# A change to a kernel

A Trainium2 kernel in Tile for eight cores. Each change is traced through the code before it is run; then its result is given, and at the end why.

## The inputs

From the reference program:

~~~python
kernel_name = 'mk_perceiver_d1_seqx_r4_5c6122'
~~~

The reference program's inputs, by name, type and shape, before any split over the cores:

~~~text
x: bfloat16 [8, 64, 256]
ctx_1024: bfloat16 [8, 1601, 256]
L0_xattn_Wq: bfloat16 [256, 256]
L0_xattn_bq: bfloat16 [256]
L0_xattn_Wk: bfloat16 [256, 256]
L0_xattn_bk: bfloat16 [256]
L0_xattn_Wv: bfloat16 [256, 256]
L0_xattn_bv: bfloat16 [256]
L0_xattn_Wo: bfloat16 [256, 256]
L0_xattn_bo: bfloat16 [256]
L0_attn_key: bfloat16 [4, 512, 256]
L0_attn_value: bfloat16 [4, 512, 256]
L0_attn_in_proj_weight: bfloat16 [768, 256]
L0_attn_out_proj_weight: bfloat16 [256, 256]
L0_ffn_Wg: bfloat16 [256, 8]
L0_ffn_bg: bfloat16 [8]
L0_ffn_W1: bfloat16 [8, 256, 1024]
L0_ffn_b1: bfloat16 [8, 1024]
L0_ffn_W2: bfloat16 [8, 1024, 256]
L0_ffn_b2: bfloat16 [8, 256]
~~~

## The kernel

This version passes the check below.

~~~python
from concourse import mybir
from concourse.libnrt import PhysicalAddress, get_dma_mask_from_physical, logical_to_physical_core_id
BF = mybir.dt.bfloat16
F32 = mybir.dt.float32
ACT = mybir.ActivationFunctionType
ALU = mybir.AluOpType
AX = mybir.AxisListType
NCH = 13
GROUPS = ([0], [1, 2, 3], [4], [5, 6], [7], [8], [9, 10], [11, 12])
VGROUPS = ([0, 1], [2, 3], [4, 5], [6, 7], [8, 9], [10, 11], [12])
def input_shard_spec():
    b = (("core_a", "core_b", "hbm"), None, None)
    return {"x": b, "ctx_1024": b}
def kernel(tc, ins, outs):
    nc = tc.nc
    out = outs[0]
    with (
        tc.sbuf_pool(name="const", bufs=1) as cp,
        tc.sbuf_pool(name="big", bufs=1) as bp,
        tc.sbuf_pool(name="work", bufs=3) as wp,
        tc.psum_pool(name="ps_s", bufs=4) as ps_s,
        tc.psum_pool(name="ps_a", bufs=1) as ps_a,
        tc.psum_pool(name="ps_m", bufs=3) as ps_m,
    ):
        body(tc, nc, ins, out, cp, bp, wp, ps_s, ps_a, ps_m)
def kp_of(ch):
    return 128 if ch < 12 else 65
def body(tc, nc, ins, out, cp, bp, wp, ps_s, ps_a, ps_m):
    V, S, P, T, D = nc.vector, nc.scalar, nc.gpsimd, nc.tensor, nc.sync
    order = tc.manual_schedule(engines={T.engine, V.engine, S.engine, P.engine})
    order.__enter__()
    wz = cp.tile([128, 128], BF, name="wz")
    V.memset(wz[:], 0.0)
    bqk = cp.tile([128, 2, 256], BF, name="bqk")
    V.memset(bqk[:], 0.0)
    ident = cp.tile([128, 128], BF, name="ident")
    V.memset(ident[:], 0.0)
    ones = cp.tile([128, 128], BF, name="ones")
    V.memset(ones[:], 1.0)
    bmask = cp.tile([128, 8, 64], BF, name="bmask")
    V.memset(bmask[:], 0.25)
    eps = cp.tile([128, 1], F32, name="eps")
    V.memset(eps[:], 1e-5)
    va, va_t = {}, {}
    for sub in VGROUPS:
        t = bp.tile([128, 2, 16, 17], BF, name=f"va{sub[0]}")
        V.memset(t[:, :, :, 16:17], 1.0)
        va_t[sub[0]] = t
        for i, ch in enumerate(sub):
            va[ch] = t[:, i]
    b2 = cp.tile([128, 256], BF, name="b2")
    V.memset(b2[:], 0.0)
    b1 = cp.tile([128, 8, 128], BF, name="b1")
    V.memset(b1[:], 0.0)
    def load_t(name, ap):
        t = bp.tile([128, 2, ap.shape[0]], BF, name=name)
        D.dma_start_transpose(out=t[:], in_=ap)
        return t
    x_sb = bp.tile([64, 256], BF, name="x_sb")
    D.dma_start(out=x_sb[:], in_=ins["x"][0])
    wk = bp.tile([128, 2, 256], BF, name="wk")
    S.dma_start(out=wk[:], in_=ins["L0_xattn_Wk"].rearrange("(c p) i -> p c i", p=128))
    wq = bp.tile([128, 2, 256], BF, name="wq")
    P.dma_start(out=wq[:], in_=ins["L0_xattn_Wq"].rearrange("(c p) i -> p c i", p=128))
    P.affine_select(out=ident[:], in_=ident[:], compare_op=ALU.not_equal, fill=1.0, base=0,
                    pattern=[[-1, 128]], channel_multiplier=1)
    P.dma_start(out=bqk[0:1, 0].rearrange("o (j a d) -> o j a d", a=2, d=16), in_=ins["L0_xattn_bq"].rearrange("(o a j d) -> o j a d", o=1, a=2, d=16))
    P.dma_start(out=bqk[0:1, 1].rearrange("o (j a d) -> o j a d", a=2, d=16), in_=ins["L0_xattn_bk"].rearrange("(o a j d) -> o j a d", o=1, a=2, d=16))
    bv = cp.tile([128, 256], BF, name="bv")
    P.dma_start(out=bv[:], in_=ins["L0_xattn_bv"].rearrange("(o d) -> o d", o=1).to_broadcast([128, 256]))
    S.preload_act_table_set("natural_log_exp_and_others")
    cin = ins["ctx_1024"][0]
    ctxT = {}
    lateT = {}
    ctxT[0] = load_t("ctxT0", cin[0:512])
    wvT = load_t("wvT", ins["L0_xattn_Wv"][:, :])
    ctxT[4] = load_t("ctxT4", cin[512:1024])
    ctxT[8] = bp.tile([128, 2, 592], BF, name="ctxT8")
    D.dma_start_transpose(out=ctxT[8][:, :, 0:576], in_=cin[1024:1600])
    with nc.allow_non_contiguous_dma(reason="the last key, transposed"):
        D.dma_start(out=ctxT[8][:, :, 576:577], in_=cin[1600:1601].rearrange("o (k p) -> p k o", p=128))
    w1, w2 = [], []
    def load_expert(e):
        a = bp.tile([128, 2, 1024], BF, name=f"w1_{e}")
        D.dma_start(out=a[:], in_=ins["L0_ffn_W1"][e].rearrange("(k p) h -> p k h", p=128))
        w1.append(a)
        a = bp.tile([128, 8, 256], BF, name=f"w2_{e}")
        D.dma_start(out=a[:], in_=ins["L0_ffn_W2"][e].rearrange("(j p) d -> p j d", p=128))
        w2.append(a)
    lateT["woT"] = load_t("woT", ins["L0_xattn_Wo"][:, :])
    load_expert(0)
    wiT = load_t("wiT", ins["L0_attn_in_proj_weight"][:, :])
    load_expert(1)
    lateT["wo2T"] = load_t("wo2T", ins["L0_attn_out_proj_weight"][:, :])
    for e in range(2, 8):
        load_expert(e)
    P.affine_select(out=bmask[:], in_=bmask[:], compare_op=ALU.is_ge, fill=0.0, base=0,
                    pattern=[[-16, 8], [0, 64]], channel_multiplier=1)
    P.affine_select(out=bmask[:], in_=bmask[:], compare_op=ALU.is_ge, fill=0.0, base=15,
                    pattern=[[16, 8], [0, 64]], channel_multiplier=-1)
    state = {"first": True, "safe": False}
    chk = cp.tile([128, 2, 8], F32, name="chk")
    def bank(dtype=F32, cols=512):
        return ps_m.tile([128, cols], dtype, tag="m", name="mbank")
    def copy(eng, o, i):
        if eng is S:
            S.activation(o, i, ACT.Copy)
        else:
            eng.tensor_copy(o, i)
    def transpose_w(src, name, eng):
        dst = bp.tile([128, 2, 256], BF, name=name)
        ps = bank(BF, 512)
        pv = ps[:].rearrange("p (k c o) -> p k c o", k=2, c=2)
        for k in range(2):
            for c in range(2):
                T.transpose(pv[:, k, c], src[:, c, k * 128:(k + 1) * 128], ident[:])
        for k in range(2):
            copy(eng, dst[:, k].rearrange("p (j a d) -> p a j d", a=2, d=16), ps[:, k * 256:(k + 1) * 256].rearrange("p (a j d) -> p a j d", a=2, d=16))
        return dst
    def warm(n, dst=None):
        if state["safe"]:
            return
        if dst is None:
            ps = bank(F32, 128)
            for _ in range(n):
                T.matmul(ps[:], wz[:], wz[:], start=True, stop=True)
        else:
            for _ in range(n):
                T.matmul(dst[:, 0:128], wz[:], wz[:], start=False, stop=False, skip_group_check=True)
    def stats(xin):
        st = wp.tile([64, 6], F32, tag="st", name="st")
        V.bn_stats(st[:], xin)
        mv = wp.tile([64, 2], F32, tag="mv", name="mv")
        V.bn_aggr(mv[:], st[:])
        lv = wp.tile([64, 1], F32, tag="lv", name="lv")
        S.activation(lv[:], mv[:, 1:2], ACT.Ln, bias=eps[0:64])
        rs = wp.tile([64, 1], F32, tag="rs", name="rs")
        S.activation(rs[:], lv[:], ACT.Exp, scale=-0.5)
        xc = wp.tile([64, 256], BF, tag="xc", name="xc")
        V.tensor_scalar(xc[:], xin, mv[:, 0:1], None, op0=ALU.subtract)
        dg = wp.tile([64, 64], BF, tag="dg", name="dg")
        V.tensor_scalar(dg[:], ident[0:64, 0:64], rs[:], None, op0=ALU.mult)
        return xc, dg
    def xpose(xc_dg, name, dup=False, dst=None):
        xc, dg = xc_dg
        ps = bank(F32, 128)
        pv = ps[:].rearrange("p (k t) -> p k t", k=2)
        for k in range(2):
            T.matmul(pv[:, k], xc[:, k * 128:(k + 1) * 128], dg[:], start=True, stop=True)
        xT = bp.tile([128, 2, 64], BF, name=name)[:] if dst is None else dst
        V.tensor_copy(xT, pv)
        if not dup:
            return xT
        xd = bp.tile([128, 2, 2, 64], BF, name=name + "d")
        S.activation(xd[:], pv.unsqueeze(2).to_broadcast([128, 2, 2, 64]), ACT.Copy)
        return xT, xd
    def attend_out(a, which, wT, X, before):
        V.reciprocal(chk[:, which], a[:, :, 0, 16])
        for i in range(2):
            rows = slice(64 * i, 64 * i + 64)
            V.tensor_tensor(oz[i][rows], a[rows, :, i, 0:16], chk[rows, which].unsqueeze(2).to_broadcast([64, 8, 16]), op=ALU.mult)
        before()
        for i in range(2):
            ps = bank(F32, 64)
            T.matmul(ps[:], oz[i][:].rearrange("p j d -> p (j d)"), i2[:, 0:64], start=True, stop=True)
            copy((S, V)[i], oT[i][:, 0:64], ps[:])
        if X is None:
            X = ps_a.tile([128, 512], F32, tag="acc", name="X")
            T.matmul(X[:, 256:512], i2[:], xbo[:], start=True, stop=False, skip_group_check=True)
        for i in range(2):
            T.matmul(X[:, 256:512], oT[i][:], wT[:, i], start=False, stop=False, skip_group_check=True)
        return X
    KT, KTg = {}, {}
    def keysT(ch, k, n):
        g = min(ch // 4 * 4, 8)
        return ctxT[g][:, k, (ch - g) * 128:(ch - g) * 128 + n]
    acc = ps_a.tile([128, 8, 2, 17], F32, tag="acc", name="acc")
    def next_s():
        return ps_s.tile([128, 512], F32, tag="s", name="s")
    bkf = cp.tile([128, 2], F32, name="bkf")
    def note(chs, c, t):
        KTg[chs[0], c] = t
        for i, ch in enumerate(chs):
            KT[ch, c] = t[:, 128 * i:128 * i + kp_of(ch)]
    def g_keys2(chs):
        n = sum(kp_of(ch) for ch in chs)
        ps = bank(F32, 2 * n)
        pv = ps[:].rearrange("p (c n) -> p c n", c=2)
        for c in range(2):
            for k in range(2):
                T.matmul(pv[:, c], wkT[:, k, c * 128:(c + 1) * 128], keysT(chs[0], k, n), start=(k == 0), stop=(k == 1))
        t = bp.tile([128, 2, n], BF, name=f"KT{chs[0]}")
        V.tensor_tensor(t[:], pv, bkf[:].unsqueeze(2).to_broadcast([128, 2, n]), op=ALU.add)
        for c in range(2):
            note(chs, c, t[:, c])
    def g_keys(chs, c, eng, ps=None, wait=False):
        n = sum(kp_of(c) for c in chs)
        ps = bank() if ps is None else ps
        for k in range(2):
            T.matmul(ps[:, 0:n], wkT[:, k, c * 128:(c + 1) * 128], keysT(chs[0], k, n), start=(k == 0), stop=(k == 1))
        t = bp.tile([128, n], BF, name=f"KT{chs[0]}_{c}")
        note(chs, c, t[:])
        def evacuate():
            if eng is S:
                S.activation(t[:], ps[:, 0:n], ACT.Identity, bias=bkf[:, c:c + 1])
            else:
                V.tensor_tensor(t[:], ps[:, 0:n], bkf[:, c:c + 1].to_broadcast([128, n]), op=ALU.add)
        if wait:
            return evacuate
        evacuate()
    def g_values(sub):
        kp = kp_of(sub[0])
        m = len(sub)
        ps = bank()
        pv = ps[:].rearrange("p (j h d) -> p j h d", j=2, d=16)
        for j, ch in enumerate(sub):
            for k in range(2):
                T.matmul(ps[0:kp, j * 256:(j + 1) * 256], keysT(ch, k, kp), wvT[:, k], start=(k == 0), stop=(k == 1))
        dst = va_t[sub[0]][0:kp, 0:m, :, 0:16]
        V.tensor_tensor(dst, pv[0:kp, 0:m],
                        bv[0:kp].rearrange("p (h d) -> p h d", d=16).unsqueeze(1).to_broadcast([kp, m, 16, 16]), op=ALU.add)
    def score(ch, c, dm=None):
        kp = kp_of(ch)
        ps = next_s()
        T.matmul(ps[0:kp], KT[ch, c], qblk[c][:].rearrange("p h q -> p (h q)"), start=True, stop=(dm is None))
        if dm is not None:
            T.matmul(ps[0:kp], ones[:, 0:kp], dm[:].rearrange("p g q -> p (g q)"), start=False, stop=True)
        pt = wp.tile([128, 512], BF, tag="pt", bufs=12, name="pt")
        S.activation(pt[0:kp], ps[0:kp], ACT.Exp)
        return pt
    def score_pair(ch):
        kp = kp_of(ch)
        ps = [next_s() for _ in range(2)]
        for c in range(2):
            for i in range(2):
                rows = slice(64 * i, 64 * i + 64)
                T.matmul(ps[i][0:kp, 256 * c:256 * c + 256], KT[ch, c][rows],
                         qblk[c][rows, 4 * i:4 * i + 4].rearrange("p h q -> p (h q)"), start=True, stop=True)
        pts = []
        for i in range(2):
            pt = wp.tile([128, 512], BF, tag="pt", bufs=12, name="pt")
            S.activation(pt[0:kp], ps[i][0:kp], ACT.Exp)
            pts.append(pt)
        return pts
    def pv_pair(acc, ch, pts):
        kp = kp_of(ch)
        for i in range(2):
            for c in range(2):
                for pp in range(2):
                    g = 4 * c + 2 * i + pp
                    T.matmul(acc[:, g].rearrange("p i e -> p (i e)"), pts[i][0:kp, 256 * c + 128 * pp:256 * c + 128 * pp + 128],
                             va[ch][0:kp].rearrange("p (i j) e -> p j i e", i=2)[:, g],
                             start=False, stop=(ch == 12), skip_group_check=True)
    def pv_acc(acc, ch, c, pt):
        kp = kp_of(ch)
        for pp in range(4):
            g = c * 4 + pp
            T.matmul(acc[:, g].rearrange("p i e -> p (i e)"), pt[0:kp, pp * 128:(pp + 1) * 128],
                     va[ch][0:kp].rearrange("p (i j) e -> p j i e", i=2)[:, g],
                     start=state["first"], stop=(ch == 12), skip_group_check=True)
            state["first"] = False
    G = GROUPS
    warm(25)
    xn1 = stats(x_sb[:])
    wkT = transpose_w(wk, "wkT", V)
    wqT = transpose_w(wq, "wqT", S)
    xn1T = xpose(xn1, "xn1T")
    evac = [g_keys(G[0], c, (S, V)[c], next_s(), True) for c in range(2)]
    psb = bank(F32, 2)
    for c in range(2):
        T.matmul(psb[:, c:c + 1], bqk[:, 1, c * 128:(c + 1) * 128], ones[:, 0:1], start=True, stop=True)
    S.activation(bkf[:], psb[:], ACT.Copy)
    psq = bank(F32, 128)
    pqv = psq[:].rearrange("p (c t) -> p c t", c=2)
    for c in range(2):
        T.matmul(pqv[:, c], bqk[:, 0, c * 128:(c + 1) * 128], ones[:, 0:64], start=True, stop=False)
        for k in range(2):
            T.matmul(pqv[:, c], wqT[:, k, c * 128:(c + 1) * 128], xn1T[:, k], start=False, stop=(k == 1))
    qT = bp.tile([128, 2, 64], BF, name="qT")
    copy(S, qT[:], pqv)
    evac[0]()
    evac[1]()
    g_keys(G[1], 0, S, next_s())
    qblk = []
    for c in range(2):
        qb = bp.tile([128, 8, 64], BF, name=f"qblk{c}")
        V.tensor_tensor(qb[:], qT[:, c].unsqueeze(1).to_broadcast([128, 8, 64]), bmask[:], op=ALU.mult)
        qblk.append(qb)
    g_keys(G[1], 1, V, next_s())
    g_values([0, 1])
    xbo = bp.tile([128, 256], BF, name="xbo")
    P.dma_start(out=xbo[0:64], in_=ins["x"][0])
    P.dma_start(out=xbo[64:128], in_=ins["L0_xattn_bo"].rearrange("(o d) -> o d", o=1).to_broadcast([64, 256]))
    wg = cp.tile([128, 2, 8], BF, name="wg")
    P.dma_start(out=wg[:], in_=ins["L0_ffn_Wg"].rearrange("(c p) e -> p c e", p=128))
    bg = cp.tile([128, 8], BF, name="bg")
    P.memset(bg[:], 0.0)
    P.dma_start(out=bg[0:1], in_=ins["L0_ffn_bg"].rearrange("(o d) -> o d", o=1))
    P.dma_start(out=b1[0:8], in_=ins["L0_ffn_b1"].rearrange("e (j p) -> j e p", p=128))
    P.dma_start(out=b2[0:8], in_=ins["L0_ffn_b2"][:, :])
    pmask = cp.tile([128, 2, 64], BF, name="pmask")
    P.tensor_tensor(pmask[:], bmask[:, 0:2], bmask[:, 2:4], op=ALU.add)
    P.tensor_tensor(pmask[:], pmask[:], bmask[:, 4:6], op=ALU.add)
    P.tensor_tensor(pmask[:], pmask[:], bmask[:, 6:8], op=ALU.add)
    i2 = cp.tile([128, 128], BF, name="i2")
    P.memset(i2[:, 64:128], 0.0)
    P.tensor_tensor(i2[:, 0:64], ident[:, 0:64], ident[:, 64:128], op=ALU.add)
    wiT2 = bp.tile([128, 2, 2, 256], BF, name="wiT2")
    cmask = cp.tile([64, 2, 64], BF, name="cmask")
    P.memset(cmask[:], 0.0)
    P.affine_select(out=cmask[:], in_=cmask[:], compare_op=ALU.is_ge, fill=-1e30, base=0,
                    pattern=[[0, 2], [1, 64]], channel_multiplier=-1)
    blk8 = cp.tile([128, 8, 64], BF, name="blk8")
    P.memset(blk8[:], 0.0)
    P.affine_select(out=blk8[:], in_=blk8[:], compare_op=ALU.not_equal, fill=1.0, base=0,
                    pattern=[[-1, 8], [0, 64]], channel_multiplier=1)
    sel8 = cp.tile([128, 8, 128], BF, name="sel8")
    P.memset(sel8[:], 0.0)
    P.affine_select(out=sel8[:], in_=sel8[:], compare_op=ALU.not_equal, fill=1.0, base=0,
                    pattern=[[-1, 8], [0, 128]], channel_multiplier=1)
    oT, oz = [], []
    for i in range(2):
        oT.append(bp.tile([128, 128], BF, name=f"oT{i}"))
        P.memset(oT[i][:, 64:128], 0.0)
        oz.append(bp.tile([128, 8, 16], BF, name=f"oz{i}"))
        P.memset(oz[i][:], 0.0)
    hgs = []
    for i in range(8):
        hgs.append(bp.tile([128, 576], BF, name=f"hg{i}"))
        P.memset(hgs[i][:, 512:576], 0.0)
    yT = bp.tile([128, 192], BF, name="yT")
    P.memset(yT[:, 128:192], 0.0)
    xn3T = bp.tile([128, 192], BF, name="xn3T")
    P.memset(xn3T[:, 128:192], 0.0)
    gt = cp.tile([128, 128], BF, name="gt")
    P.memset(gt[:], 0.0)
    v2 = bp.tile([128, 2, 8, 17], BF, name="v2")
    P.memset(v2[:], 0.0)
    P.memset(v2[0:64, :, 0:4, 16:17], 1.0)
    P.memset(v2[64:128, :, 4:8, 16:17], 1.0)
    for i in range(2):
        for k in range(2):
            P.tensor_copy(wiT2[:, i, k].rearrange("p (j a d) -> p a j d", a=2, d=16),
                          wiT[:, k, 256 * i:256 * i + 256].rearrange("p (a j d) -> p a j d", a=2, d=16))
    pts = {}
    def K(*chs):
        return lambda: g_keys2(chs)
    def Vp(*sub):
        return lambda: g_values(sub)
    def PV(*chs):
        return lambda: [pv_pair(acc, ch, pts[ch]) for ch in chs]
    def PV0():
        for c, pt in first:
            pv_acc(acc, 0, c, pt)
    first = [(c, score(0, c)) for c in range(2)]
    g_values([2, 3])
    for batch, work in (
        ([1, 2], [K(4), K(5, 6), K(7), PV0]),
        ([3, 4], [Vp(4, 5), PV(1, 2)]),
        ([5, 6], [K(8), K(9, 10), PV(3, 4)]),
        ([7, 8], [Vp(6, 7), K(11, 12), PV(5)]),
        ([9, 10], [Vp(8, 9), Vp(10, 11)]),
        ([11, 12], [PV(6, 7, 8), Vp(12), PV(9, 10, 11, 12)]),
    ):
        for ch in batch:
            pts[ch] = score_pair(ch)
        for f in work:
            f()
    def masks():
        s2 = [next_s() for _ in range(4)]
        for c in range(2):
            for g in range(4):
                T.matmul(s2[g][64 * c:64 * c + 64, 0:128], ident[0:64, 0:64], cmask[:].rearrange("p h k -> p (h k)"),
                         start=True, stop=False, skip_group_check=True)
        return s2
    s2 = masks()
    X = attend_out(acc, 0, lateT["woT"], None, lambda: warm(7, s2[3][:, 256:384]))
    psc = bank(F32, 16)
    for e in range(6, 8):
        T.matmul(psc[:, 8 * e - 48:8 * e - 40], b1[:, e], ident[:, 0:8], start=True, stop=True)
    b1c = cp.tile([128, 2, 8], F32, name="b1c")
    S.activation(b1c[:].rearrange("p e j -> p (e j)"), psc[:], ACT.Copy)
    parts = (range(1, 4), range(4, 8))
    every = [bp.tile([64, len(part), 256], BF, name=f"every{part[0]}") for part in parts]
    for t in every:
        P.memset(t[:], 0.0)
    mine = bp.tile([64, 256], BF, name="mine")
    def rest(X, s2):
        warm(21, s2[3][:, 256:384])
        xn2T, xn2d = xpose(stats(X[0:64, 256:512]), "xn2T", True)
        warm(6, s2[3][:, 256:384])
        psq = bank(F32, 128)
        pq = psq[:].rearrange("p (c t) -> p c t", c=2)
        psk = bank(F32, 128)
        pk = psk[:].rearrange("p (c t) -> p c t", c=2)
        for i, o in enumerate((pq, pk)):
            for c in range(2):
                for k in range(2):
                    T.matmul(o[:, c], wiT2[:, i, k, c * 128:(c + 1) * 128], xn2T[:, k], start=(k == 0), stop=(k == 1))
        psv = bank(F32, 256)
        for k in range(2):
            T.matmul(psv[:], xn2d[:, k].rearrange("p i t -> p (i t)"), wiT[:, k, 512:768], start=(k == 0), stop=(k == 1))
        qb2 = wp.tile([128, 2, 2, 64], BF, name="qb2")
        V.tensor_tensor(qb2[:], pq.unsqueeze(2).to_broadcast([128, 2, 2, 64]), pmask[:].unsqueeze(1).to_broadcast([128, 2, 2, 64]), op=ALU.mult)
        kT2 = wp.tile([128, 2, 64], BF, name="kT2")
        S.activation(kT2[:], pk, ACT.Copy)
        if state["safe"]:
            nm = wp.tile([128, 8], F32, name="nm")
            for c in range(2):
                for g in range(4):
                    ps = bank(F32, 64)
                    T.matmul(ps[:], cmask[:].rearrange("p h q -> p (h q)"), ident[0:64, 0:64], start=True, stop=False)
                    T.matmul(ps[:], qb2[32 * g:32 * g + 32, c].rearrange("p a q -> p (a q)"), kT2[32 * g:32 * g + 32, c],
                             start=False, stop=True)
                    i = 4 * c + g
                    V.tensor_reduce(nm[:, i:i + 1], ps[:], axis=AX.X, op=ALU.max, negate=True)
                    dm = wp.tile([128, 128], BF, tag="dm2", name="dm2")
                    V.tensor_scalar(dm[:], ident[:], nm[:, i:i + 1], None, op0=ALU.mult)
                    T.matmul(s2[g][64 * c:64 * c + 64, 0:128], ones[:, 0:64], dm[:], start=False, stop=False, skip_group_check=True)
        for g in range(4):
            for c in range(2):
                T.matmul(s2[g][64 * c:64 * c + 64, 0:128], kT2[32 * g:32 * g + 32, c],
                         qb2[32 * g:32 * g + 32, c].rearrange("p a q -> p (a q)"), start=False, stop=True, skip_group_check=True)
        warm(6)
        pvv = psv[:].rearrange("p (a j d) -> p a j d", a=2, d=16)
        V.tensor_copy(v2[0:64, :, 0:4, 0:16], pvv[0:64, :, 0:4])
        V.tensor_copy(v2[64:128, :, 4:8, 0:16], pvv[64:128, :, 4:8])
        acc2 = bank(F32, 272)[:].rearrange("p (j a e) -> p j a e", a=2, e=17)
        for g in range(4):
            p2 = wp.tile([128, 128], BF, tag="p2", bufs=4, name="p2")
            S.activation(p2[:], s2[g][:, 0:128], ACT.Exp)
            for c in range(2):
                T.matmul(acc2[:, 4 * c + g].rearrange("p a e -> p (a e)"), p2[:], v2[:, :, 4 * c + g], start=True, stop=True)
        hbanks = {}
        def bias(e, ps):
            hbanks[e] = ps
            T.matmul(ps[:], b1[:, e], blk8[:].rearrange("p j t -> p (j t)"), start=True, stop=False, skip_group_check=True)
        def meanwhile():
            bias(0, next_s())
            bias(1, next_s())
            warm(3, hbanks[1])
        attend_out(acc2, 1, lateT["wo2T"], X, meanwhile)
        if not state["safe"]:
            good = wp.tile([128, 2, 2, 8], BF, name="good")
            P.tensor_scalar(good[:, 0], chk[:], 2.0 ** 60, None, op0=ALU.is_le)
            P.tensor_scalar(good[:, 1], chk[:], 2.0 ** -60, None, op0=ALU.is_ge)
            flag = cp.tile([1, 1], mybir.dt.int32, name="flag")
        bias(2, next_s())
        bias(3, next_s())
        bias(4, bank())
        bias(5, bank())
        if not state["safe"]:
            psf = bank(F32, 32)
            T.matmul(psf[:], ones[:], good[:].rearrange("p a b h -> p (a b h)"), start=True, stop=True)
        warm(6, hbanks[5])
        st3 = stats(X[0:64, 256:512])
        if not state["safe"]:
            mn = wp.tile([1, 1], F32, name="mn")
            V.tensor_reduce(mn[:], psf[0:1], axis=AX.X, op=ALU.min)
            V.tensor_scalar(flag[:], mn[:], 127.5, None, op0=ALU.is_lt)
        x3 = xpose(st3, "x3", dst=xn3T[:, 0:128].rearrange("p (k t) -> p k t", k=2))
        def up(e):
            biased = e in hbanks
            if not biased:
                hbanks[e] = next_s()
            ps = hbanks[e]
            for j in range(8):
                for k in range(2):
                    T.matmul(ps[:, j * 64:(j + 1) * 64], w1[e][:, k, j * 128:(j + 1) * 128], x3[:, k],
                             start=(not biased and k == 0), stop=(k == 1), skip_group_check=True)
        def gelu(e):
            h = wp.tile([128, 8, 64], BF, tag="h", bufs=4, name="h")
            S.activation(h[:].rearrange("p j t -> p (j t)"), hbanks[e][:], ACT.Gelu)
            hg = hgs[e]
            V.tensor_tensor(hg[:, 0:512].rearrange("p (j t) -> p j t", j=8), h[:], gb[:, e].unsqueeze(1).to_broadcast([128, 8, 64]), op=ALU.mult)
            return hg
        def late_bias(e):
            hb = wp.tile([128, 8, 64], F32, tag="hb", bufs=2, name="hb")
            V.tensor_tensor(hb[:], hbanks[e][:].rearrange("p (j t) -> p j t", j=8), b1c[:, e - 6].unsqueeze(2).to_broadcast([128, 8, 64]), op=ALU.add)
            hbanks[e] = hb[:].rearrange("p j t -> p (j t)")
        def down(e, hg, n=8):
            for j in range(n):
                for c in range(2):
                    T.matmul(yps[c], w2[e][:, j, c * 128:(c + 1) * 128], hg[:, j * 64:(j + 1) * 64],
                             start=False, stop=(e == 7 and j == n - 1), skip_group_check=True)
        warm(5, hbanks[5])
        psl = bank(F32, 8)
        T.matmul(psl[:], ones[:], bg[:], start=True, stop=False)
        for k in range(2):
            T.matmul(psl[:], xn3T[:, 64 * k:64 * k + 128], wg[:, k], start=False, stop=(k == 1))
        up(0)
        up(1)
        m8 = wp.tile([64, 8], F32, name="m8")
        V.max(m8[:], psl[0:64])
        nm1 = wp.tile([64, 1], F32, name="nm1")
        V.tensor_scalar(nm1[:], m8[:, 0:1], -1.0, None, op0=ALU.mult)
        ex = wp.tile([64, 8], F32, name="ex")
        sm = wp.tile([64, 1], F32, name="sm")
        S.activation(ex[:], psl[0:64], ACT.Exp, bias=nm1[:], accum_out=sm[:])
        sel = wp.tile([64, 8], F32, name="sel")
        V.tensor_scalar(sel[:], psl[0:64], m8[:, 1:2], None, op0=ALU.is_ge)
        V.reciprocal(sm[:], sm[:])
        V.scalar_tensor_tensor(gt[0:64, 0:8], ex[:], sm[:], sel[:], op0=ALU.mult, op1=ALU.mult)
        up(2)
        psgt = bank(F32, 64)
        T.matmul(psgt[:], gt[:], ident[:, 0:64], start=True, stop=True)
        gT = wp.tile([128, 64], BF, name="gT")
        V.tensor_copy(gT[:], psgt[:])
        up(3)
        psg = bank(F32, 512)
        for e in range(8):
            T.matmul(psg[:, e * 64:(e + 1) * 64], sel8[:, e], gT[:], start=True, stop=True)
        gb = wp.tile([128, 8, 64], BF, name="gb")
        psgv = psg[:].rearrange("p (e t) -> p e t", e=8)
        V.tensor_copy(gb[:, 0:2], psgv[:, 0:2])
        up(4)
        up(5)
        hg = {0: gelu(0), 1: gelu(1)}
        yb = next_s()
        yps = [yb[:, 0:64], yb[:, 64:128]]
        for c in range(2):
            T.matmul(yps[c], b2[:, c * 128:(c + 1) * 128], gT[:], start=(c == 0), stop=False, skip_group_check=True)
        V.tensor_copy(gb[:, 2:8], psgv[:, 2:8])
        down(0, hg[0])
        down(1, hg[1])
        for e in range(2, 5):
            hg[e] = gelu(e)
        up(6)
        late_bias(6)
        hg[5] = gelu(5)
        down(2, hg[2])
        up(7)
        late_bias(7)
        for e in range(6, 8):
            hg[e] = gelu(e)
        for e in range(3, 7):
            down(e, hg[e])
        hg = hg[7]
        down(7, hg, 5)
        V.tensor_copy(yT[:, 0:128], yb[:, 0:128])
        for j in range(5, 8):
            T.matmul(X[:, 256:512], hg[:, j * 64:j * 64 + 128], w2[7][:, j], start=False, stop=False, skip_group_check=True)
        for c in range(2):
            T.matmul(X[:, 256 + c * 128:384 + c * 128], yT[:, 64 * c:64 * c + 128], ident[:], start=False, stop=(c == 1), skip_group_check=True)
        if not state["safe"]:
            state["unsafe"] = nc.values_load(flag[:], min_val=0, max_val=1)
        V.tensor_copy(mine[:], X[0:64, 256:512])
    rest(X, s2)
    order.__exit__(None, None, None)
    def cross_safe():
        dms = []
        for c in range(2):
            mx = wp.tile([128, 4, len(GROUPS)], F32, tag="mx", name="mx")
            for gi, chs in enumerate(GROUPS):
                n = sum(kp_of(ch) for ch in chs)
                for pp in range(4):
                    ps = bank()
                    T.matmul(ps[:, 0:n], qblk[c][:, 2 * pp:2 * pp + 2].rearrange("p h q -> p (h q)"), KTg[chs[0], c], start=True, stop=True)
                    V.tensor_reduce(mx[:, pp, gi:gi + 1], ps[:, 0:n], axis=AX.X, op=ALU.max)
            nm = wp.tile([128, 4], F32, tag="nmx", name="nmx")
            V.tensor_reduce(nm[:], mx[:], axis=AX.X, op=ALU.max, negate=True)
            dm = bp.tile([128, 4, 128], BF, name=f"dm{c}")
            for pp in range(4):
                V.tensor_scalar(dm[:, pp], ident[:], nm[:, pp:pp + 1], None, op0=ALU.mult)
            dms.append(dm)
        acc = ps_a.tile([128, 8, 2, 17], F32, tag="acc", name="acc3")
        state["first"] = True
        for ch in range(NCH):
            for c in range(2):
                pv_acc(acc, ch, c, score(ch, c, dms[c]))
        return attend_out(acc, 0, lateT["woT"], None, lambda: None)
    state["safe"] = True
    with tc.If(state["unsafe"], preferred_fallthrough_block=False):
        rest(cross_safe(), masks())
    with tc.collective(replica_groups=[list(range(8))], shared_outs=[t[:] for t in every], sems=2) as cc:
        for arm in tc.SwitchCoreId([P.engine]):
            first = arm.logical - arm.logical % 8
            chip = [PhysicalAddress.from_phys(logical_to_physical_core_id(first + k, arm.node_id_4), node_id=arm.node_id_4) for k in range(8)]
            masks = [get_dma_mask_from_physical(pa.phys, chip[0].phys) for pa in chip]
            rank = arm.logical % 8
            if rank == 0:
                cc.wait_entry_barrier(synchronizes=[t[:] for t in every])
            for part, t, recv in zip(parts, every, cc.sems):
                if rank == 0:
                    cc.wait_inc(recv, sum(masks[k].bit_count() for k in part), acquire=[t[:]])
                elif rank in part:
                    cc.remote_dma(t[:, rank - part[0]], mine[:], remote_sem=recv, pid=chip[0].pnc, routing_id=chip[0].rid, dma_engine_mask=masks[rank])
    D.dma_start(out=out[0], in_=mine[:])
    for part, t, eng in zip(parts, every, (P, D)):
        eng.dma_start(out=out[part[0]:part[-1] + 1].rearrange("r p f -> p r f"), in_=t[:])
~~~

## The check

Each version is built for the chip and then run in the instruction-level simulator with its race detector on. The run must end, and the outputs must be finite and agree with the reference within bounds. A version can fail by a data race, a semaphore race, a deadlock, NaN or inf, wrong values, a read of memory that it has not written, or a refusal by the build. The simulator fills memory that was never written with NaN and refuses most reads of bytes that still belong to an earlier tile. Tile gives a tile its slot at its first write; tiles of one tag take their slots in the order in which the code first writes them, while other ready work may be reordered; a deadlock over slots is found when the kernel is built. The race detector takes semaphore waits and drains, with what follows from them, as order. Queue order serves between TensorE's matmuls and transposes, except in the row-tile case below; on another engine it does not order a compute instruction's write after an earlier compute instruction's read, whatever the distance. It also counts as data races, when nothing orders them, two engines on one PSUM bank and 32-partition quadrant, reads included; two matmuls from different row tiles of one tiling mode into one bank and quadrant; and two Pool instructions in which different Q7 cores both read or both write the same 16 partitions, the cores being counted from each operand's start partition. A wait on an engine's compute instruction covers its earlier compute instructions. Most reads of SBUF or PSUM bytes last written under another tensor's name are refused, padding included.

## Change 1, to the kernel above

~~~diff
--- before.py
+++ after.py
@@ -18,14 +18,12 @@
         tc.sbuf_pool(name="const", bufs=1) as cp,
         tc.sbuf_pool(name="big", bufs=1) as bp,
         tc.sbuf_pool(name="work", bufs=3) as wp,
-        tc.psum_pool(name="ps_s", bufs=4) as ps_s,
-        tc.psum_pool(name="ps_a", bufs=1) as ps_a,
-        tc.psum_pool(name="ps_m", bufs=3) as ps_m,
+        tc.psum_pool(name="ps", bufs=1) as psum,
     ):
-        body(tc, nc, ins, out, cp, bp, wp, ps_s, ps_a, ps_m)
+        body(tc, nc, ins, out, cp, bp, wp, psum)
 def kp_of(ch):
     return 128 if ch < 12 else 65
-def body(tc, nc, ins, out, cp, bp, wp, ps_s, ps_a, ps_m):
+def body(tc, nc, ins, out, cp, bp, wp, psum):
     V, S, P, T, D = nc.vector, nc.scalar, nc.gpsimd, nc.tensor, nc.sync
     order = tc.manual_schedule(engines={T.engine, V.engine, S.engine, P.engine})
     order.__enter__()
@@ -98,10 +96,13 @@
                     pattern=[[-16, 8], [0, 64]], channel_multiplier=1)
     P.affine_select(out=bmask[:], in_=bmask[:], compare_op=ALU.is_ge, fill=0.0, base=15,
                     pattern=[[16, 8], [0, 64]], channel_multiplier=-1)
+    rings = {"s": ["s0", "s1", "s2", "s3"], "m": ["m0", "m1", "m2"]}
     state = {"first": True, "safe": False}
     chk = cp.tile([128, 2, 8], F32, name="chk")
     def bank(dtype=F32, cols=512):
-        return ps_m.tile([128, cols], dtype, tag="m", name="mbank")
+        tag = rings["m"].pop(0)
+        rings["m"].append(tag)
+        return psum.tile([128, cols], dtype, tag=tag, name="mbank")
     def copy(eng, o, i):
         if eng is S:
             S.activation(o, i, ACT.Copy)
@@ -165,7 +166,7 @@
             T.matmul(ps[:], oz[i][:].rearrange("p j d -> p (j d)"), i2[:, 0:64], start=True, stop=True)
             copy((S, V)[i], oT[i][:, 0:64], ps[:])
         if X is None:
-            X = ps_a.tile([128, 512], F32, tag="acc", name="X")
+            X = psum.tile([128, 512], F32, tag="acc", name="X")
             T.matmul(X[:, 256:512], i2[:], xbo[:], start=True, stop=False, skip_group_check=True)
         for i in range(2):
             T.matmul(X[:, 256:512], oT[i][:], wT[:, i], start=False, stop=False, skip_group_check=True)
@@ -174,9 +175,11 @@
     def keysT(ch, k, n):
         g = min(ch // 4 * 4, 8)
         return ctxT[g][:, k, (ch - g) * 128:(ch - g) * 128 + n]
-    acc = ps_a.tile([128, 8, 2, 17], F32, tag="acc", name="acc")
+    acc = psum.tile([128, 8, 2, 17], F32, tag="acc", name="acc")
     def next_s():
-        return ps_s.tile([128, 512], F32, tag="s", name="s")
+        tag = rings["s"].pop(0)
+        rings["s"].append(tag)
+        return psum.tile([128, 512], F32, tag=tag, name="s")
     bkf = cp.tile([128, 2], F32, name="bkf")
     def note(chs, c, t):
         KTg[chs[0], c] = t
@@ -352,20 +355,24 @@
     def PV0():
         for c, pt in first:
             pv_acc(acc, 0, c, pt)
+    rings["s"].insert(0, "m2")
+    rings["m"].remove("m2")
     first = [(c, score(0, c)) for c in range(2)]
     g_values([2, 3])
     for batch, work in (
         ([1, 2], [K(4), K(5, 6), K(7), PV0]),
-        ([3, 4], [Vp(4, 5), PV(1, 2)]),
-        ([5, 6], [K(8), K(9, 10), PV(3, 4)]),
-        ([7, 8], [Vp(6, 7), K(11, 12), PV(5)]),
-        ([9, 10], [Vp(8, 9), Vp(10, 11)]),
+        ([3, 4], [Vp(4, 5), K(8), PV(1)]),
+        ([5, 6], [K(9, 10), PV(2, 3)]),
+        ([7, 8], [Vp(6, 7), K(11, 12), PV(4)]),
+        ([9, 10], [Vp(8, 9), Vp(10, 11), PV(5)]),
         ([11, 12], [PV(6, 7, 8), Vp(12), PV(9, 10, 11, 12)]),
     ):
         for ch in batch:
             pts[ch] = score_pair(ch)
         for f in work:
             f()
+    rings["s"].remove("m2")
+    rings["m"].append("m2")
     def masks():
         s2 = [next_s() for _ in range(4)]
         for c in range(2):
@@ -449,6 +456,8 @@
         bias(3, next_s())
         bias(4, bank())
         bias(5, bank())
+        held = rings["m"][1:]
+        del rings["m"][1:]
         if not state["safe"]:
             psf = bank(F32, 32)
             T.matmul(psf[:], ones[:], good[:].rearrange("p a b h -> p (a b h)"), start=True, stop=True)
@@ -545,6 +554,7 @@
         if not state["safe"]:
             state["unsafe"] = nc.values_load(flag[:], min_val=0, max_val=1)
         V.tensor_copy(mine[:], X[0:64, 256:512])
+        rings["m"] += held
     rest(X, s2)
     order.__exit__(None, None, None)
     def cross_safe():
@@ -563,7 +573,7 @@
             for pp in range(4):
                 V.tensor_scalar(dm[:, pp], ident[:], nm[:, pp:pp + 1], None, op0=ALU.mult)
             dms.append(dm)
-        acc = ps_a.tile([128, 8, 2, 17], F32, tag="acc", name="acc3")
+        acc = psum.tile([128, 8, 2, 17], F32, tag="acc", name="acc3")
         state["first"] = True
         for ch in range(NCH):
             for c in range(2):
~~~

### Trace

1. The hunks in order.
 - Pools: `ps_s` (4), `ps_a` (1) and `ps_m` (3) become one PSUM pool `ps` with `bufs=1`; `body` takes `psum`.
 - `rings`: tags s0..s3 and m0..m2. `bank()` and `next_s()` pop the head tag and append it again.
 - X, acc and acc3 keep tag `acc`, now in the single pool.
 - Before the scores, `m2` moves to the head of the s ring. Work lists change: K(8) moves earlier, and PV(2), PV(4) and PV(5) move later. After the loop `m2` goes back.
 - In `rest`, `held = rings["m"][1:]` and `del`, then `rings["m"] += held` at the end.

2. Space. The tags are s0..s3, m0..m2 and acc, eight with one slot each. Every tile is at most 512 fp32, or 2 KiB. The Trainium skill gives eight 2 KiB banks per partition, so 8 of 8 are used. The BF tiles of `transpose_w` are 1 KiB on m1 and m2, below the tag's maximum. It fits exactly.

3. Is a name used before it exists? `rings` is set before `bank` is defined and long before the first `warm(25)`. `held` is local to `rest` and assigned on both calls. No missing name.

4. Prologue, rings by hand. warm m0; wk m1; wq m2; xn1 m0; G[0] s0, s1; psb m1; psq m2; G[1] s2, s3; g_values([0,1]) m0. The rings are then s=[s0..s3], m=[m1,m2,m0]. Each tile's reader is coded before the next tile of its tag: `evac[0]()` and `evac[1]()` for s0 and s1 come before the scores, and `copy(S, qT[:], pqv)` for m2 comes before the first score. The `warm` tile has no reader, and xn1's matmul follows it on TensorE. Could that be the row-tile conflict? `wz` spans all 128 rows and `xc` spans 64, so they are not two row tiles of one mode; the queue order serves.

5. Loan of m2. s=[m2,s0,s1,s2,s3], m=[m1,m0]. Score 0 takes m2 and s0; g_values([2,3]) takes m1. Then 12 score pairs make 26 `next_s` calls in all. 26 mod 5 = 1, so call 26 (chunk 12, i=1) is m2 and the ring ends as [s0,s1,s2,s3,m2]. `remove("m2")` leaves [s0,s1,s2,s3]. The m calls are 1 + 3 + 2 + 1 + 2 + 2 + 1 = 12 on two tags, ending as [m1,m0], then [m1,m0,m2]. A later `bank()` on m2 waits for chunk 12's Exp, which is coded before it.

6. Reordered work: is anything consumed before it is made? K(4), K(5,6) and K(7) precede batches 2 to 4. K(8) is in batch 2 and K(9,10) in batch 3, before scores 8, 9 and 10. K(11,12) is in batch 4. Values: PV(1) uses [0,1], PV(2,3) uses [2,3], PV(4) and PV(5) use Vp(4,5), and the rest follow Vp(6,7), Vp(8,9), Vp(10,11) and Vp(12). PV0 still comes first and carries `start=state["first"]`. Chunks 0 to 12 each occur once.

7. `pt` has 12 buffers, two per chunk. Later PVs keep more alive. Batch [7,8]: chunks 4 to 8, 10 tiles. Batch [9,10]: PV(4) has run, chunks 5 to 10, 12 tiles, exactly full. Batch [11,12]: chunks 6 to 12 would be 14. Does this lock? Chunk 11's tiles take chunk 5's slots, freed by PV(5) in the previous batch. Chunk 12's Exp on ScalarE waits for PV(6). TensorE's order is score 11, score 12, PV(6). Score 12 uses calls 25 and 26 (s3, m2), whose earlier tiles are calls 20 and 21, read by the Exps of chunks 9 and 10. So TensorE reaches PV(6) without needing chunk 12's Exp. The wait runs one way and resolves.

8. Two m banks during the loop. K(5,6) on m1 waits for VectorE's evacuation of values [2,3], which stands earlier in VectorE's order. Each later trip waits on an evacuation already coded. No cycle under the manual order.

9. First `rest`. masks: s2 = s0..s3. attend_out m1, m0; psc m2; m=[m1,m0,m2]. xpose m1; psq m0; psk m2; psv m1, whose operands `xn2d` already need the ScalarE read of m1. `warm(6)` m0 after qb2 has read psq. acc2 m2 after kT2. bias 0 and 1 on s0 and s1 after the Exps of s2. attend_out m1, m0. bias 2 and 3 on s2 and s3. bias 4 on m2 after acc2's reads, bias 5 on m1. m=[m0,m2,m1], so `held` = [m2,m1], exactly the two banks kept by hbanks 4 and 5.

10. Everything else then cycles on m0: psf, x3, psl, psgt, psg. psf's reader `V.tensor_reduce(mn[:], psf[0:1]...)` stands before xpose. psl's last reader (`sel`) is before psgt's operand `gt`. psgt's reader makes gT, which psg needs. yb takes s0 after gelu(0), up(6) s1 after gelu(1), up(7) s2 after gelu(2); all these gelus are coded earlier. It ends with m=[m0,m2,m1], s=[s3,s0,s1,s2].

11. The safe branch, outside the manual order. cross_safe makes 64 `bank` calls (mod 3 = 1): m=[m2,m1,m0]; 26 scores (mod 4 = 2): s=[s1,s2,s3,s0]. acc3 waits for X's last read, `V.tensor_copy(mine...)`. attend_out m2, m1. masks s1, s2, s3, s0. rest: xpose m0, psq m2, psk m1, psv m0; m=[m2,m1,m0].

12. The eight-trip `nm` loop takes m2, m1, m0, and so on. Its third trip wants m0 while psv lies there, and psv's readers, the two `V.tensor_copy(v2...)`, are coded after the loop. Is this a slot deadlock? `order.__exit__` has already run, so VectorE is not held to code order here. The copies need only psv's matmuls and v2's old readers, which ran before the branch. They are ready while the third trip's matmul waits, and ready work may be reordered. m0 is then freed and the loop goes on. It closes on that freedom, and is the tightest place.

13. Rest of the safe pass. Eight trips leave m=[m0,m2,m1]; acc2 m0; attend_out m2, m1; bias 4 on m0, bias 5 on m2; m=[m1,m0,m2], `held`=[m0,m2]. The chain x3, psl, psgt, psg runs on m1. yb s1, up(6) s2 and up(7) s3 follow gelus 0, 1 and 2. Consistent.

14. Written bits. By the Trainium skill a first_mm matmul clears its whole bank on the quadrants it writes. Each moved tile still begins with `start=True`, and no two live tiles share a bank, so changed bank numbers leave the sums alone. Reads still cover only columns written in the same tile.

15. Weighing. No race or stale read was found. The riskiest access is the safe branch's third `nm` trip on m0, closed by the v2 copies being ready outside the manual order. The full `pt` ring closes on TensorE's order. Forecast: it passes, with a slot deadlock at build as the remaining risk.

Verdict before the run: it passes the check (chance of passing: 77 in 100).

### Result

The version passed the check.

## Why change 1 passed

A near version deadlocked:

~~~text
concourse.bass_interp.DeadlockException: Deadlock detected!
Tile mbank_877 (needed by I-878, InstMatmult from kernel.py::150) is waiting for a slot of tag 'm2' of pool 'ps' (bufs=1); all of that tag's slots are held by mbank_850.
If the tiles on a line above must be live at the same time, raise bufs= for their tag or give some of them another tag.
Core 0, ins I-879, InstMatmult from kernel.py::150 deadlocked waiting for instruction I-878, InstMatmult from kernel.py::150 to start in instruction I-879
Core 0, ins I-880, InstTensorCopy from kernel.py::152 deadlocked waiting for instruction I-879, InstMatmult from kernel.py::150 to complete in instruction I-880
[cut]
~~~

From that version to this one:

~~~diff
--- before.py
+++ after.py
@@ -457,4 +457,6 @@
         bias(4, bank())
         bias(5, bank())
+        held = rings["m"][1:]
+        del rings["m"][1:]
         if not state["safe"]:
             psf = bank(F32, 32)
@@ -553,4 +555,5 @@
             state["unsafe"] = nc.values_load(flag[:], min_val=0, max_val=1)
         V.tensor_copy(mine[:], X[0:64, 256:512])
+        rings["m"] += held
     rest(X, s2)
     order.__exit__(None, None, None)
~~~

The place that could most easily break is the bank cycle after `bias(4, bank())` and `bias(5, bank())`. In the first `rest`, those tiles take m2 and m1, leaving the ring [m0, m2, m1]. Both stay live until `gelu(4)` and `gelu(5)`, which follow `up(4)` and `up(5)`, and these read `x3`.

In the near version psf takes m0 and the xpose for `x3` takes m2. Its matmul needs bias 4's bank, which frees only after work that needs `x3`: a cycle. The message fits: counted from the diff's hunk headers, line 150 is the `T.matmul(pv[:, k], ...)` of `xpose` and line 152 is its `V.tensor_copy(xT, pv)`. Of the xposes before the safe branch only the one for `x3` falls on m2, and there the ring has bias 4's tile on m2, so mbank_877 is the xpose tile and mbank_850 is bias 4's. `held = rings["m"][1:]` with `del rings["m"][1:]` takes exactly m2 and m1 out, so psf, x3, psl, psgt and psg share m0, each after the earlier tile's reader. `rings["m"] += held` gives the tags back for the safe branch.

The rule, from the message and the code: a one-slot tag admits no second live tile. Before the change, one tag with `bufs=3` gave any free slot, so two held banks left a third. The near version's cycle is found at build, so nothing reaches a chip.

The trace in hindsight. The forecast was right. Steps 9 and 10 decided it: `held` = [m2, m1] is exactly the pair of banks under hbanks 4 and 5, and the later tiles run on m0 alone. The near version's message confirms that m2 is the tag on which the cycle would have closed. Step 15 put the greatest risk at the safe branch's third `nm` trip instead; the pass settles that the build finds no slot cycle there, nor at the full `pt` ring of step 7. Step 12 leaned on the scheduler running the ready v2 copies.

To carry over. When a tag with several slots is split into one-slot tags handed out in rotation, list the tiles held across later allocations and check that no allocation on which a held tile's last reader depends is given that tile's tag.
